# Start-up reordered so that edge-list setup interleaves with the first feature product, with paired source indices for the one-hot build

A Trainium2 kernel in raw Bass, reviewed for correctness before it was run.

## The reference

~~~python
import numpy as np
import jax
import jax.numpy as jnp
def _softmax(x, axis=-1):
    return jax.nn.softmax(x, axis=axis)
def _gelu(x):
    return jax.nn.gelu(x, approximate=True)
def _silu(x):
    return jax.nn.silu(x)
def _sigmoid(x):
    return jax.nn.sigmoid(x)
def _layernorm(x, axis=-1, eps=1e-05):
    m = jnp.mean(x, axis=axis, keepdims=True)
    v = jnp.var(x, axis=axis, keepdims=True)
    return (x - m) / jnp.sqrt(v + eps)
def _scatter_add(tgt, idx, src, axis=0):
    return tgt.at[idx].add(src)
def _segment_sum(src, seg, n):
    return jax.ops.segment_sum(src, seg, n)
kernel_name = 'mk_gnn_resnorm_d2_gnn_r16_efde8f'
def setup_inputs(seed: int=0):
    np.random.seed(seed)
    _w = jnp.asarray
    def _rec_inputs():
        import jax
        import jax.numpy as jnp
        _gk = jax.random.key(seed)
        x = -6.415e-05 + 1 * jax.random.normal(jax.random.fold_in(_gk, 1), (625, 1024), jnp.float32)
        src = jax.random.randint(jax.random.fold_in(_gk, 2), (20000,), 0, 625, jnp.int32)
        dst = jax.random.randint(jax.random.fold_in(_gk, 3), (20000,), 0, 625, jnp.int32)
        _o = jnp.argsort(dst, stable=True)
        src = src[_o]
        dst = dst[_o]
        edge_type_8 = jax.random.randint(jax.random.fold_in(_gk, 13), (20000,), 0, 8, jnp.int32)
        return (x, src, dst, edge_type_8)
    x, src, dst, edge_type_8 = _rec_inputs()
    def _L0_gnn_setup():
        import jax, jax.numpy as jnp
        import numpy as np
        NEG_SLOPE = 0.1
        EPS = 1e-05
        key = jax.random.key(seed)
        k1, k2, k3, k4, k5 = jax.random.split(key, 5)
        N, E, DIN, DOUT = (625, 10000, 1024, 1024)
        x = jax.random.normal(k1, (N, DIN), dtype=jnp.float32)
        W = jax.random.normal(k2, (DIN, DOUT), dtype=jnp.float32) * 0.02
        a = jax.random.normal(k3, (1, 2 * DOUT), dtype=jnp.float32) * 0.02
        src = jax.random.randint(k4, (E,), 0, N, dtype=jnp.int64)
        dst = jax.random.randint(k5, (E,), 0, N, dtype=jnp.int64)
        return {'x': x, 'W': W, 'a': a, 'src': src, 'dst': dst}
    _L0_gnn_all = _L0_gnn_setup()
    _L0_gnn_in = {k: v for k, v in _L0_gnn_all.items() if k in ('W', 'a')}
    del _L0_gnn_all
    def _L1_gnn_setup():
        import jax, jax.numpy as jnp
        import numpy as np
        N, D, R, E = (625, 1024, 8, 5000)
        def _rgcn(x, edge_index, edge_type, weight, root, bias):
            src, dst = (edge_index[0], edge_index[1])
            msgs = x[src]
            out = x @ root + bias
            n = x.shape[0]
            for r in range(weight.shape[0]):
                mask = (edge_type == r).astype(x.dtype)
                sums = jax.ops.segment_sum(msgs * mask[:, None], dst, num_segments=n)
                cnt = jax.ops.segment_sum(mask, dst, num_segments=n)
                mean = sums / jnp.maximum(cnt, 1.0)[:, None]
                out = out + mean @ weight[r]
            return out
        key = jax.random.key(seed)
        ks = jax.random.split(key, 8)
        s = 1.0 / np.sqrt(D)
        x = jax.random.normal(ks[0], (N, D), dtype=jnp.float32)
        edge_index = jax.random.randint(ks[1], (2, E), 0, N, dtype=jnp.int64)
        edge_type = jax.random.randint(ks[2], (E,), 0, R, dtype=jnp.int64)
        weight = jax.random.normal(ks[3], (R, D, D), dtype=jnp.float32) * s
        root = jax.random.normal(ks[4], (D, D), dtype=jnp.float32) * s
        bias = jnp.zeros((D,), dtype=jnp.float32)
        w_gate = jax.random.normal(ks[5], (2 * D, D), dtype=jnp.float32) * (1.0 / np.sqrt(2 * D))
        b_gate = jnp.zeros((D,), dtype=jnp.float32)
        return {'x': x, 'edge_index': edge_index, 'edge_type': edge_type, 'weight': weight, 'root': root, 'bias': bias, 'w_gate': w_gate, 'b_gate': b_gate}
    _L1_gnn_all = _L1_gnn_setup()
    _L1_gnn_in = {k: v for k, v in _L1_gnn_all.items() if k in ('weight', 'root', 'bias', 'w_gate', 'b_gate')}
    del _L1_gnn_all
    return {'x': x, 'src': src, 'dst': dst, 'edge_type_8': edge_type_8, 'L0_gnn_W': _L0_gnn_in['W'], 'L0_gnn_a': _L0_gnn_in['a'], 'L1_gnn_weight': _L1_gnn_in['weight'], 'L1_gnn_root': _L1_gnn_in['root'], 'L1_gnn_bias': _L1_gnn_in['bias'], 'L1_gnn_w_gate': _L1_gnn_in['w_gate'], 'L1_gnn_b_gate': _L1_gnn_in['b_gate']}
def reference(x, src, dst, edge_type_8, L0_gnn_W, L0_gnn_a, L1_gnn_weight, L1_gnn_root, L1_gnn_bias, L1_gnn_w_gate, L1_gnn_b_gate):
    import jax
    import jax.numpy as jnp
    def _L0_gnn_ref(x, W, a, src, dst):
        import jax, jax.numpy as jnp
        import numpy as np
        NEG_SLOPE = 0.1
        EPS = 1e-05
        N = x.shape[0]
        d = W.shape[1]
        h = x @ W
        a_l, a_r = (a[0, :d], a[0, d:])
        al = h @ a_l
        ar = h @ a_r
        e = jnp.exp(-jax.nn.leaky_relu(al[src] + ar[dst], negative_slope=NEG_SLOPE))
        rowsum = jax.ops.segment_sum(e, src, num_segments=N)
        h_prime = jax.ops.segment_sum(e[:, None] * h[dst], src, num_segments=N)
        h_prime = h_prime / (rowsum[:, None] + EPS)
        return jax.nn.elu(h_prime)
    def _L1_gnn_ref(x, edge_index, edge_type, weight, root, bias, w_gate, b_gate):
        import jax, jax.numpy as jnp
        import numpy as np
        N, D, R, E = (625, 1024, 8, 5000)
        def _rgcn(x, edge_index, edge_type, weight, root, bias):
            src, dst = (edge_index[0], edge_index[1])
            msgs = x[src]
            out = x @ root + bias
            n = x.shape[0]
            for r in range(weight.shape[0]):
                mask = (edge_type == r).astype(x.dtype)
                sums = jax.ops.segment_sum(msgs * mask[:, None], dst, num_segments=n)
                cnt = jax.ops.segment_sum(mask, dst, num_segments=n)
                mean = sums / jnp.maximum(cnt, 1.0)[:, None]
                out = out + mean @ weight[r]
            return out
        u = _rgcn(x, edge_index, edge_type, weight, root, bias)
        z = jnp.concatenate([u, x], axis=1) @ w_gate + b_gate
        h = jnp.tanh(u) * z + x * (1.0 - z)
        return h
    edge_index = jnp.stack([src, dst])
    x = _layernorm(x + _L0_gnn_ref(x, L0_gnn_W, L0_gnn_a, src, dst), axis=-1)
    x = _layernorm(x + _L1_gnn_ref(x, edge_index, edge_type_8, L1_gnn_weight, L1_gnn_root, L1_gnn_bias, L1_gnn_w_gate, L1_gnn_b_gate), axis=-1)
    return x
_drawn_inputs = setup_inputs
def setup_inputs(seed=0):
    import zlib
    import numpy as np
    out = dict(_drawn_inputs(seed))
    spreads = {'L1_gnn_bias': (0.0, 0.1), 'L1_gnn_b_gate': (0.0, 0.1)}
    factors = {}
    for name, (base, spread) in spreads.items():
        noise = np.random.default_rng([zlib.crc32(name.encode()), seed]).standard_normal(out[name].shape)
        drawn = base * np.exp(spread * noise) if base else spread * noise
        out[name] = jnp.asarray(drawn.astype(out[name].dtype))
    for name, factor in factors.items():
        out[name] = (out[name] * factor).astype(out[name].dtype)
    return out
~~~

## The kernel before

This version passed the check below.

Parts that the change does not touch are left out, as marked.

~~~python
import concourse.bass as bass
from concourse import mybir
from contextlib import ExitStack
def gat_rgcn_kernel(nc, dst_cols, src_cols, type_cols, dst_units, xT, x, weights, a, bias, b_gate, counts_dram, out):
    f32 = mybir.dt.float32
    f32r = mybir.dt.float32r
    bf16 = mybir.dt.bfloat16
    f16 = mybir.dt.float16
    i32 = mybir.dt.int32
    i16 = mybir.dt.int16
    ALU = mybir.AluOpType
    ACT = mybir.ActivationFunctionType
    X = mybir.AxisListType.X
    ds = bass.ds
    N, D = x.shape
    P = 128
    KT = D // P
    NT = -(-N // P)
    NP = NT * P
    H2 = D // 2
    R = counts_dram.shape[0]
    EPS = 1e-5
    SLOPE = 0.1
    FLT_MAX = 3.4028234e38
    TILES = dst_cols.shape[1]
    BODY = 5
    SLOT = [0, 1, 2, 0, 3]
    SLOTS = 1 + max(SLOT)
    SLOT_BEFORE = [max(b for b in range(2 * BODY) if b < s + BODY and SLOT[b % BODY] == SLOT[s]) % BODY for s in range(BODY)]
    ALL_TILES = -(-TILES // BODY) * BODY
    STARTS = ALL_TILES - BODY + 1
    LOOP_END = STARTS * (ALL_TILES // BODY)
    SUB = 2
    UNITS = dst_units.shape[0]
    WIN = P // R
    WINDOWS = NP // WIN
    PER = P // WIN
    CODES = NT * R
    SPLIT = NP // 2
    NE = N + N % 2
    NCOL = [(0, 320), (320, NE - 320)]
    PART_A = H2 // P
    RING = 4
    STEPS = R + 1
    ITEMS = 1 + 2 * KT
    GB = 3
    SUMS = 2 * KT
    def rows(t):
        return P if t < NT - 1 else N - P * (NT - 1)
    C_dram = nc.dram_tensor("C_dram", (R, NT, P, NP), f32, kind="Internal").ap()
    ctx = ExitStack()
    with ctx:
        def sem(name):
            return ctx.enter_context(nc.semaphore(name))
        def sb(name, shape, dt, where=ctx):
            return where.enter_context(nc.sbuf_tensor(name, shape, dt))
# ... lines 57 to 60 left out
        w_lo = [sb(f"w_lo{b}", [P, H2], f32r) for b in range(RING)]
        ident_r = sb("ident", [P, P], f32r)
        ones_r = sb("ones_r", [P, P], f32r)
        eps_col = sb("eps_col", [P, 1], f32)
# ... lines 65 to 76 left out
        dots = sb("dots", [P, 4 * NT], f32)
        key = sb("key", [P, ALL_TILES], f32)
        table = sb("table", [P, NP], f16)
        ident = ident_r[:, :].bitcast(f32)
        ones = ones_r[:, :].bitcast(f32)
        with ExitStack() as first:
            xT_raw = sb("xT_raw", [P, KT, N], f32, first)
# ... lines 84 to 89 left out
        def h_part(low, half, t, p=P):
            return h_parts[0:p, 2 * half + low, t, :]
        with ExitStack() as early:
            oh_s = sb("oh_s", [P, ALL_TILES * P], bf16, early)
            Cst = [None, sb("Cst1", [P, NT, R, P], f32r, early)]
            Cst[0] = sb("Cst0", [P, NT, R, P], f32r, early)
            lohi_row = sb("lohi_row", [1, WINDOWS], i32, early)
            zeros = sb("zeros", [P, P], bf16, early)
            with ExitStack() as setup:
                ints = sb("ints", [P, 3, TILES], i32, setup)
                src_tile = sb("src_tile", [P, TILES], i32, setup)
                src_in = sb("src_in", [P, TILES], i32, setup)
                src_h = sb("src_h", [P, ALL_TILES], f16, setup)
                code_f = sb("code_f", [P, TILES], f32, setup)
                iota_s = sb("iota_s", [P, P], f16, setup)
                part_col = sb("part_col", [P, 1], f32, setup)
                win_edge = sb("win_edge", [P, 2], f32, setup)
                lohi = sb("lohi", [WINDOWS, 8], f32, setup)
                units_i = sb("units_i", [UNITS, SUB * P], i32, setup)
                unit_mm = sb("unit_mm", [UNITS, 2, SUB], f32, setup)
                unit_diag = sb("unit_diag", [UNITS, 2, SUB, UNITS], f32, setup)
                iota_up = sb("iota_up", [P, SUB, UNITS], f32, setup)
                iota_down = sb("iota_down", [P, SUB, UNITS], f32, setup)
                iota_body = sb("iota_body", [P, ALL_TILES // BODY], f32, setup)
                reach = sb("reach", [WINDOWS, 2, SUB * UNITS], f32, setup)
            att16 = sb("att16", [P, NT, NP], i16, early)
            hot = sb("hot", [P, SLOTS * NP], bf16, early)
# ... lines 117 to 138 left out
        ps = ctx.enter_context(nc.psum_tensor("ps", [P, 8 * H2], f32))
        def bank(b, p=P, c0=0, c=H2):
            return ps[0:p, b * H2 + c0:b * H2 + c0 + c]
        def pair(b, p=P):
            return ps[0:p, 2 * b * H2:2 * (b + 1) * H2]
        def xw_bank(t):
            return t if t < NT - 1 else 7
        SUM_BANK = 7
# ... lines 147 to 230 left out
        SEG_Z = 2
        SEG_U = 4
        SEG_G = SEG_U + 2 * STEPS
# ... lines 234 to 242 left out
        Q = H2 // 2
        ALL = KT * NT
        SPREAD = 20
        def items(w):
            lo, hi = [ALL * v // SPREAD for v in (w, w + 1)] if w < SPREAD else (ALL, ALL)
            return [divmod(i, NT) for i in range(lo, hi)]
        SPLIT_AT = {RING - 1: 0, RING: 2, RING + 1: 5, RING + 2: 7, RING + 3: 10}
        DRAIN_FROM = SPREAD - 2
        AL_W = DRAIN_FROM + NT
        E_W, MULT_W = [], []
        for j in range(NT):
            E_W.append(max(AL_W + 2 + 2 * j, MULT_W[j - 2] + 3 if j >= 2 else 0))
            MULT_W.append(max(E_W[j] + 3, PER * j + 13))
        def hp_w(j, t):
            return MULT_W[j] + 3 + t if j < NT - 2 else WINDOWS
        PE_ENGINE, DVE_ENGINE = mybir.EngineType.PE, mybir.EngineType.DVE
        def window_range(engine, w):
            why = "a start and a count of passes over the edge list, worked out above"
            return nc.values_load(lohi_row[0:1, w:w + 1], engines=(engine,), min_val=0, max_val=LOOP_END - 1,
                                  skip_runtime_bounds_check_because=why)
        block = ctx.enter_context(nc.Block())
        @block.sync
        def _(sp):
            def load_chunk(n, k, at=None, first=False):
                if not first:
                    sp.wait_ge(w_lo_done, 8 * n + k - RING + 1)
# ... lines 269 to 272 left out
                    if k < KT - RING:
                        load_chunk(n, k + RING)
                    elif not last:
                        load_chunk(n + 1, k + RING - KT)
            def flush(j):
                sp.wait_ge(window_copied, PER * (j + 1) + 1)
                for m in range(NT):
                    sp.dma_start(C_dram[:, m, :, j * P:(j + 1) * P].rearrange("r p n -> p r n"),
                                 Cst[j % 2][:, m, :, :].bitcast(f32)).then_inc(flushed[j], 16)
            def load_counts(i):
                sp.dma_start(C_hi[:, :, :].bitcast(f32), C_dram[ds(i, 1), :, :, :].rearrange("o m p n -> p (o m) n"))\
                  .then_inc(c_here, 16)
            sp.dma_start(units_i[:, :], dst_units).then_inc(edges_here, 16)
            sp.dma_start(ints[:, 0, :], dst_cols).then_inc(edges_here, 16)
            sp.dma_start(ints[:, 1, :], src_cols).then_inc(edges_here, 16)
            sp.dma_start(ints[:, 2, :], type_cols).then_inc(edges_here, 16)
            for k in range(KT):
                if k < RING:
                    load_chunk(0, k, first=True)
                sp.dma_start(xT_raw[:, k, :], xT[k * P:(k + 1) * P, :]).then_inc(xT_here[k], 16)
            sp.dma_start(a_bc[:, :], a[0, :].partition_broadcast(P)).then_inc(a_here, 16)
            load_ahead(0)
            load_ahead(1)
            for j in range(NT - 1):
                flush(j)
            for j in range(NT - 1):
                sp.wait_ge(flushed[j], 16 * NT)
            sp.wait_ge(turned, 2 * (NT - 1))
            for t in range(NT):
                even = P if t < NT - 1 else rows(t) // 16 * 16
                sp.dma_start(u[0:even, t, :], x[t * P:t * P + even, :]).then_inc(x_here[t], 16)
                if even < rows(t):
                    sp.dma_start(u[even:rows(t), t, :], x[t * P + even:N, :]).then_inc(x_here[t], 16)
# ... lines 306 to 331 left out
            step_loads(R - 2, False)
            step_loads(R - 1, True)
            for n in range(SEG_U + 2 * R, SEG_G):
                load_ahead(n)
# ... lines 336 to 350 left out
        def _(pool):
            pool.iota(iota_i[:, :], pattern=[[1, CODES], [P // 2, WIN]], base=0, channel_multiplier=0).then_inc(pool_consts, 1)
            pool.iota(part_col[:, :], pattern=[[0, 1]], base=0, channel_multiplier=1,
                      allow_small_or_imprecise_dtypes=True).then_inc(pool_consts, 1)
            pool.iota(iota_s[:, :], pattern=[[1, P]], base=0, channel_multiplier=0,
                      allow_small_or_imprecise_dtypes=True).then_inc(pool_consts, 1)
            pool.iota(iota_up[:, :, :], pattern=[[1, SUB], [SUB, UNITS]], base=1, channel_multiplier=0,
                      allow_small_or_imprecise_dtypes=True).then_inc(pool_consts, 1)
            pool.iota(iota_down[:, :, :], pattern=[[-1, SUB], [-SUB, UNITS]], base=1000, channel_multiplier=0,
                      allow_small_or_imprecise_dtypes=True).then_inc(pool_consts, 1)
            pool.iota(iota_body[:, :], pattern=[[BODY, ALL_TILES // BODY]], base=0, channel_multiplier=0,
                      allow_small_or_imprecise_dtypes=True).then_inc(pool_consts, 1)
            def split_chunk(n, k):
                pool.wait_ge(w_hi_done, 8 * n + k + 1)
                pool.tensor_tensor(w_lo[k % RING][:, :], w_raw[k % RING][:, :], w_hi[k % RING][:, :].bitcast(f32),
                                   ALU.subtract).then_inc(w_lo_done, 1)
            def last_chunk(k):
                pool.wait_ge(last_hi_done, k + 1)
                pool.tensor_tensor(last_w(1, k), last_raw[k][:, :], last_w(0, k).bitcast(f32),
                                   ALU.subtract).then_inc(last_lo_done, 1)
            def split_ahead(n, last=False):
                for k in range(KT):
                    if k < KT - RING:
                        split_chunk(n, k + RING)
                    elif not last:
                        split_chunk(n + 1, k + RING - KT)
            pool.wait_ge(window_counted, WINDOWS)
            for k in range(RING):
                split_chunk(SEG_Z, k)
            for t in range(NT):
                pool.wait_ge(x1_hi_done, t + 1)
                pool.tensor_tensor(x1_lo[0:rows(t), t, :], u[0:rows(t), t, :], x1_hi[0:rows(t), t, :].bitcast(f32),
                                   ALU.subtract).then_inc(x1_lo_done, 1)
            split_ahead(SEG_Z)
            split_ahead(SEG_Z + 1)
# ... lines 386 to 408 left out
        def _(act):
# ... lines 410 to 506 left out
            def square(t):
                r = slice(0, rows(t))
                act.wait_ge(y_done, t + 1)
                nc.scalar.activation(et[t % 2][r, :], u[r, t, :], ACT.Square, bias=neg_mean[r, t:t + 1],
                                     accum_out=y_sq[r, t:t + 1]).then_inc(y_sq_done, 1)
            def std(t0, t1):
                act.wait_ge(y_sq_done, t1)
                nc.scalar.activation(rstd[:, t0:t1], y_sq[:, t0:t1], ACT.Sqrt, bias=eps_col[:, :], scale=1.0 / D).then_inc(std_done, 1)
            def x1T_high(t):
                act.wait_ge(x1T_ready, t + 1)
# ... lines 517 to 606 left out
        def _(dve):
            steps = [0]
            def step(ins):
                steps[0] += 1
                ins.then_inc(dve_step, 1)
                dve.wait_ge(dve_step, steps[0])
            v = nc.vector
            dve.sem_inc(u_drained, NT)
            dve.sem_inc(g_drained, ITEMS)
            v.memset(ones, 1.0)
            v.memset(zeros[:, :], 0.0)
            v.memset(eps_col[:, :], EPS)
            v.memset(mv[:, :, :], 1.0)
            v.memset(scale[0][:, :], 1.0)
            v.memset(src_h[:, :], 0.0)
            v.memset(key[:, :], -1.0)
            v.memset(y_sq[:, :], 1.0)
            step(v.memset(dots[:, :], 0.0))
            dve.wait_ge(pool_consts, 6)
            v.tensor_scalar(table[:, :], iota_i[:, :], 1.0 / (P // 2), None, ALU.mult)
            v.tensor_scalar(ident_r[:, :], iota_s[:, :], part_col[:, :], None, ALU.is_equal)
            v.tensor_scalar(win_edge[:, 0:1], part_col[:, :], float(WIN), None, ALU.mult)
            step(v.tensor_scalar(win_edge[:, 1:2], part_col[:, :], float(WIN), float(WIN - 1), ALU.mult, ALU.add))
            dve.wait_ge(edges_here, 64)
            tiles_i = units_i[:, :].rearrange("u (s e) -> u s e", s=SUB)
            v.tensor_reduce(unit_mm[:, 0, :], tiles_i, X, ALU.max)
            step(v.tensor_reduce(unit_mm[:, 1, :], tiles_i, X, ALU.min))
            for c in range(2):
                for h in range(SUB):
                    d = v.tensor_scalar(unit_diag[:, c, h, :], ident[0:UNITS, 0:UNITS], unit_mm[:, c, h:h + 1], None, ALU.mult)
            d.then_inc(units_diag_done, 1)
            v.tensor_scalar(src_in[:, :], ints[:, 1, :], P - 1, None, ALU.bitwise_and)
            step(v.tensor_scalar(src_tile[:, :], ints[:, 1, :], 7, None, ALU.arith_shift_right))
            v.tensor_copy(src_h[:, 0:TILES], src_in[:, :])
            step(v.scalar_tensor_tensor(code_f[:, :], src_tile[:, :], float(R), ints[:, 2, :], ALU.mult, ALU.add))
            step(v.scalar_tensor_tensor(key[:, 0:TILES], code_f[:, :], 1.0 / (P // 2), ints[:, 0, :], ALU.mult, ALU.add))
            dve.wait_ge(units_bcast, 1)
            step(v.scalar_tensor_tensor(reach[:, 0, :], ps[0:WINDOWS, 4 * H2:4 * H2 + SUB * UNITS], win_edge[0:WINDOWS, 0:1],
                                        iota_down[0:WINDOWS, :, :].rearrange("p s u -> p (s u)"), ALU.is_ge, ALU.mult))
            step(v.scalar_tensor_tensor(reach[:, 1, :], ps[0:WINDOWS, 5 * H2:5 * H2 + SUB * UNITS], win_edge[0:WINDOWS, 1:2],
                                        iota_up[0:WINDOWS, :, :].rearrange("p s u -> p (s u)"), ALU.is_le, ALU.mult))
            step(v.tensor_reduce(lohi[:, 0:2], reach[:, :, :], X, ALU.max))
            step(v.tensor_scalar(lohi[:, 2:3], lohi[:, 0:1], -1.0, 1000.0, ALU.mult, ALU.add))
            step(v.tensor_scalar(lohi[:, 3:4], lohi[:, 2:3], 1.0, lohi[:, 1:2], ALU.add, ALU.max))
            step(v.tensor_tensor(lohi[:, 4:5], lohi[:, 3:4], lohi[:, 2:3], ALU.subtract))
            step(v.tensor_scalar(reach[:, 0, 0:ALL_TILES // BODY], iota_body[0:WINDOWS, :], lohi[:, 4:5], None, ALU.is_lt))
            step(v.tensor_reduce(lohi[:, 5:6], reach[:, 0, 0:ALL_TILES // BODY], X, ALU.add))
            step(v.tensor_scalar(lohi[:, 7:8], lohi[:, 5:6], -float(BODY), float(ALL_TILES), ALU.mult, ALU.add))
            step(v.tensor_tensor(lohi[:, 6:7], lohi[:, 2:3], lohi[:, 7:8], ALU.min))
            step(v.tensor_scalar(lohi[:, 5:6], lohi[:, 5:6], -float(STARTS), float(LOOP_END), ALU.mult, ALU.add))
            v.tensor_tensor(lohi[:, 7:8], lohi[:, 5:6], lohi[:, 6:7], ALU.add).then_inc(lohi_done, 1)
            def split_low(n, k):
                dve.wait_ge(w_hi_done, 8 * n + k + 1)
                v.tensor_tensor(w_lo[k % RING][:, :], w_raw[k % RING][:, :], w_hi[k % RING][:, :].bitcast(f32),
                                ALU.subtract).then_inc(w_lo_done, 1)
            def one_hots(t0, t1):
                n = t1 - t0
                v.tensor_tensor(oh_s[:, t0 * P:t1 * P].rearrange("p (t s) -> p t s", s=P),
                                iota_s[:, :].unsqueeze(1).broadcast_to([P, n, P]),
                                src_h[:, t0:t1].unsqueeze(2).broadcast_to([P, n, P]), ALU.is_equal).then_inc(oh_done, 1)
            for k in range(KT):
                if k == 1:
                    dve.wait_ge(lohi_turned, 1)
                    v.tensor_copy(lohi_row[:, :], ps[0:1, 6 * H2:6 * H2 + WINDOWS]).then_inc(row_done, 1)
                dve.wait_ge(xT_hi_done, k + 1)
                v.tensor_tensor(M_lo[0][:, k, 0:N], xT_raw[:, k, :], M_hi[0][:, k, 0:N].bitcast(f32), ALU.subtract)\
                 .then_inc(xT_lo_done, 1)
                split_low(0, k)
                one_hots(ALL_TILES * k // KT, ALL_TILES * (k + 1) // KT)
            dve.wait_ge(row_done, 1)
            def low_h(t):
                r = slice(0, rows(t))
                dve.wait_ge(h_hi_done, t + 1)
                dve.wait_ge(u_drained, NT + t + 1)
                v.tensor_tensor(h_part(1, 0, t, rows(t)), h_raw[r, t, :], h_part(0, 0, t, rows(t)).bitcast(f32),
                                ALU.subtract).then_inc(h_lo_done, 1)
            def dot(half, lr, t, source, junk):
                r = slice(0, rows(t))
                at = (2 * half + lr) * NT + t
                v.scalar_tensor_tensor(junk[r, :], source, 1.0, a_bc[r, half * H2 + lr * D:half * H2 + lr * D + H2],
                                       ALU.mult, ALU.mult, accum_out=dots[r, at:at + 1]).then_inc(dot_done, 1)
            def drain_h(t):
                r = slice(0, rows(t))
                o = bank(xw_bank(t), rows(t))
                dve.wait_ge(h_hi_done, NT + t + 1)
                if t >= 1:
                    dve.wait_ge(dot_done, 2 * NT + 2 * t)
                for lr in range(2):
                    dot(1, lr, t, o, M_lo[0][:, lr, 0:H2])
                v.tensor_tensor(h_part(1, 1, t, rows(t)), o, h_part(0, 1, t, rows(t)).bitcast(f32),
                                ALU.subtract).then_inc(u_drained, 1)
            for k in range(RING - 1):
                split_low(1, k)
            def leaky(j):
                dve.wait_ge(sum_done, j + 1)
                v.scalar_tensor_tensor(tmp[j % 2][:, :], tmp[j % 2][:, :], SLOPE, tmp[j % 2][:, :], ALU.mult, ALU.max)\
                 .then_inc(leaky_done, 1)
            def att_mult(j):
                dve.wait_ge(exp_done, j + 1)
                dve.wait_ge(turned_read, 2 * j + 2)
                v.scalar_tensor_tensor(tmp[j % 2][:, :], tmp[j % 2][:, :], FLT_MAX, att16[:, j, :], ALU.min, ALU.mult)\
                 .then_inc(att_done, 1)
            def att_low(j):
                dve.wait_ge(attT_hi_done, j + 1)
                v.tensor_tensor(M_lo[0][:, j, :], tmp[j % 2][:, :], M_hi[0][:, j, :].bitcast(f32), ALU.subtract)\
                 .then_inc(attT_lo_done, 1)
            turn = dve.alloc_register("dve_turn")
            dve.reg_mov(turn, 0)
            for w in range(WINDOWS):
                first_pass = window_range(DVE_ENGINE, w)
                with dve.Fori(first_pass, LOOP_END, STARTS + BODY) as i:
                    dve.reg_add(turn, turn, 1)
                    n = dve.snap(turn, min_val=1, max_val=WINDOWS * ALL_TILES)
                    tile = dve.snap(i % STARTS)
                    for s in range(BODY):
                        dve.wait_ge(counted[SLOT_BEFORE[s]], n)
                        v.tensor_scalar(hot[:, SLOT[s] * NP:(SLOT[s] + 1) * NP], table[:, :], float(WIN * w),
                                        key[:, ds(tile + s, 1)], ALU.add, ALU.is_equal).then_inc(built[s], 1)
                for k in range(RING - 1, KT):
                    if w == SPLIT_AT[k] + 1:
                        split_low(1, k)
                if w < NT:
                    low_h(w)
                if NT <= w < 3 * NT:
                    t, lr = divmod(w - NT, 2)
                    if w == NT:
                        dve.wait_ge(a_here, 16)
                    else:
                        dve.wait_ge(dot_done, w - NT)
                    dot(0, lr, t, h_raw[0:rows(t), t, :], h_part(1, 1, NT - 1))
                if DRAIN_FROM <= w < DRAIN_FROM + NT:
# ... lines 738 to 740 left out
                if w == AL_W:
                    dve.wait_ge(dot_done, 4 * NT)
                    step(v.tensor_tensor(alr[:, :], dots[:, 0:2 * NT], dots[:, 2 * NT:4 * NT], ALU.add))
                    for t in range(NT):
                        d = v.tensor_scalar(diag[:, t * P:(t + 1) * P], ident, alr[:, t:t + 1], None, ALU.mult)
                    d.then_inc(diag_done, 1)
                for j in range(NT):
# ... lines 748 to 758 left out
            v.tensor_scalar(rowsum[:, :], bank(SUM_BANK, c=2 * NT).rearrange("p (t c) -> p t c", c=2)[:, :, 0],
                            EPS, None, ALU.add).then_inc(sums_read, 1)
            dve.wait_ge(sums_read, 1)
            v.reciprocal(rowsum[:, :], rowsum[:, :]).then_inc(rowsum_done, 1)
            def add_elu(t):
# ... lines 764 to 766 left out
                dve.wait_ge(hp_read, t + 1)
                step(v.scalar_tensor_tensor(gt[t % 2][r, :], et[t % 2][r, :], 1.0, gt[t % 2][r, :], ALU.min, ALU.add))
                step(v.scalar_tensor_tensor(u[r, t, :], gt[t % 2][r, :], -1.0, u[r, t, :], ALU.add, ALU.add,
                                            accum_out=y_sum[r, t:t + 1]))
                v.tensor_scalar(neg_mean[r, t:t + 1], y_sum[r, t:t + 1], -1.0 / D, None, ALU.mult).then_inc(y_done, 1)
            def normalize(t0, t1, batch):
                dve.wait_ge(std_done, batch)
                step(v.reciprocal(rstd[:, t0:t1], rstd[:, t0:t1]))
                for t in range(t0, t1):
                    r = slice(0, rows(t))
                    v.tensor_scalar(u[r, t, :], u[r, t, :], neg_mean[r, t:t + 1], rstd[r, t:t + 1], ALU.add, ALU.mult)\
                     .then_inc(x1_done, 1)
            def x1T_low(t):
                dve.wait_ge(x1T_hi_done, t + 1)
                v.tensor_tensor(M_lo[0][:, :, t * P:t * P + rows(t)],
                                pair(x1T_pair(t)).rearrange("p (k n) -> p k n", k=KT)[:, :, 0:rows(t)],
                                M_hi[0][:, :, t * P:t * P + rows(t)].bitcast(f32), ALU.subtract).then_inc(x1T_lo_done, 1)
            add_elu(0)
            add_elu(1)
# ... lines 786 to 797 left out
            for half in range(2):
                for t in range(NT):
                    r, c = slice(0, rows(t)), slice(half * H2, (half + 1) * H2)
                    dve.wait_ge(u_ready, NT * (SEG_Z + half) + t + 1)
                    v.tensor_tensor(z[r, t, c], bank(t, rows(t)), z[r, t, c], ALU.add).then_inc(u_drained, 1)
            dve.wait_ge(u_here, 16 * NT)
            def add_u(i, odd, half, t):
# ... lines 805 to 808 left out
                v.scalar_tensor_tensor(u[r, t, half * H2:(half + 1) * H2], bank(t, rows(t)), scale[odd][r, t:t + 1],
                                       u[r, t, half * H2:(half + 1) * H2], ALU.mult, ALU.add).then_inc(u_drained, 1)
            def invert(i, odd):
                dve.wait_ge(g_ready, ITEMS * i + 1)
                v.tensor_scalar(scale[1 - odd][:, :], bank(5, c=2 * NT).rearrange("p (t c) -> p t c", c=2)[:, :, 0],
                                1.0, None, ALU.max).then_inc(g_drained, 1)
                dve.wait_ge(g_drained, ITEMS * (i + 1) + 1)
                v.reciprocal(scale[1 - odd][:, :], scale[1 - odd][:, :]).then_inc(scale_ready, 1)
            def sum_low(i, odd, e):
                c0, cn = NCOL[e % 2]
                dve.wait_ge(sum_hi_done, SUMS * i + e + 1)
                v.tensor_tensor(M_lo[1 - odd][:, e // 2, c0:c0 + cn], bank(5 + (e + 1) % GB, c=cn),
                                M_hi[1 - odd][:, e // 2, c0:c0 + cn].bitcast(f32), ALU.subtract).then_inc(g_drained, 1)
            def step_work(i, odd):
                for half in range(2):
# ... lines 824 to 844 left out
            def minus_x(t):
                r = slice(0, rows(t))
                dve.wait_ge(tanh_done, t + 1)
                dve.wait_ge(xf_done, t + 1)
                step(v.tensor_tensor(u[r, t, :], u[r, t, :], xf[r, t, :], ALU.subtract))
            def gated(o, r, t, c):
                step(v.tensor_tensor(o, o, z[r, t, c], ALU.add))
                step(v.tensor_tensor(o, o, u[r, t, c], ALU.mult))
            def gate(t, half, from_bank):
                r, c = slice(0, rows(t)), slice(half * H2, (half + 1) * H2)
                dve.wait_ge(u_ready, NT * (SEG_G + half) + t + 1)
                o = bank(from_bank, rows(t))
                gated(o, r, t, c)
                v.scalar_tensor_tensor(u[r, t, c], xf[r, t, c], 2.0, o, ALU.mult, ALU.add,
                                       accum_out=h_sum[r, t, half:half + 1]).then_inc(u_drained, 1)
                dve.wait_ge(u_drained, NT * (SEG_G + half) + t + 1 + NT)
            quarters = stats[:, 0:2, :, :].rearrange("p a b s -> p (a b) s")
            def gate_quarter(q, from_bank, from_col):
# ... lines 863 to 867 left out
                gated(o, r, t, c)
                step(v.scalar_tensor_tensor(u[r, t, c], xf[r, t, c], 2.0, o, ALU.mult, ALU.add))
                step(v.bn_stats(quarters[r, q, :], u[r, t, c]))
            def normalized(t, mean, op):
                r = slice(0, rows(t))
                dve.wait_ge(std2_done, t + 1)
                step(v.reciprocal(rstd[r, t:t + 1], rstd[r, t:t + 1]))
                v.tensor_scalar(u[r, t, :], u[r, t, :], mean, rstd[r, t:t + 1], op, ALU.mult).then_inc(y2_done, 1)
            for t in range(NT):
                minus_x(t)
# ... lines 878 to 882 left out
            for t in range(NT - 1):
                r = slice(0, rows(t))
                gate(t, 1, last_bank(t))
                v.tensor_scalar(h_neg_mean[r, t:t + 1], h_sum[r, t, 1:2], h_sum[r, t, 0:1], -1.0 / D, ALU.add, ALU.mult)\
                 .then_inc(h_mean_done, 1)
                normalized(t, h_neg_mean[r, t:t + 1], ALU.add)
            r = slice(0, rows(NT - 1))
            for q in range(2, 4):
                gate_quarter(q, last_bank(NT - 1) + q - 2, 0)
            v.bn_aggr(mv[r, NT - 1, :], quarters[r, :, :]).then_inc(var_done, 1)
            normalized(NT - 1, mv[r, NT - 1, 0:1], ALU.subtract)
        @block.tensor
        def _(pe):
            mm = nc.tensor.matmul
            for s in range(BODY):
                if SLOT_BEFORE[s] >= s:
                    pe.sem_inc(counted[SLOT_BEFORE[s]], 1)
            pe.wait_ge(units_diag_done, 1)
            for c in range(2):
                last = mm(ps[0:WINDOWS, (4 + c) * H2:(4 + c) * H2 + SUB * UNITS], ones[0:UNITS, 0:WINDOWS],
                          unit_diag[:, c, :, :].rearrange("u s v -> u (s v)"), start=True, stop=True)
            last.then_inc(units_bcast, 1)
            pe.wait_ge(lohi_done, 1)
            mm(ps[0:1, 6 * H2:6 * H2 + WINDOWS], lohi[:, 7:8], ident[0:WINDOWS, 0:WINDOWS],
               start=True, stop=True).then_inc(lohi_turned, 1)
            def product_item(k, t, lhs_hi, lhs_lo, opens, closes_, to=None):
                c = slice(t * P, t * P + rows(t))
                o = bank(t if to is None else to, rows(t))
                mm(o, lhs_hi[:, k, c], w_hi[k % RING][:, :], start=opens, stop=False)
                mm(o, lhs_lo[:, k, c], w_hi[k % RING][:, :], start=False, stop=False)
                last = mm(o, lhs_hi[:, k, c], w_lo[k % RING][:, :], start=False, stop=closes_)
                if closes_:
                    last.then_inc(u_ready, 1)
                elif t == NT - 1:
                    last.then_inc(w_used, 1)
            def xw_item(half, k, t):
                if t == 0:
                    pe.wait_ge(w_lo_done, 8 * half + k + 1)
                    if half == 0:
                        pe.wait_ge(xT_lo_done, k + 1)
                if k == 0:
                    pe.wait_ge(u_drained, NT * half + t + 1)
                product_item(k, t, M_hi[0], M_lo[0], k == 0, k == KT - 1, to=xw_bank(t))
            for i in range(ALL):
                xw_item(0, *divmod(i, NT))
            def turn_counts(j, part, blocks=None):
                m0, m1 = turn_blocks(part)
                pe.wait_ge(window_copied, PER * (j + 1) + 1)
                if turn_bank(j, part) == 4:
                    pe.wait_ge(turned_read, 2 * j + part)
                for m in blocks or range(m0, m1):
                    for r in range(R):
                        last = mm(bank(turn_bank(j, part), c0=(m - m0) * P, c=P), Cst[j % 2][:, m, r, :], ident_r[:, :],
                                  start=r == 0, stop=r == R - 1)
                if m == m1 - 1:
                    last.then_inc(turned, 1)
            def att_h(t, d, half):
                c, k = slice(t * P, t * P + rows(t)), slice(0, rows(d))
                o = bank(2 * hp_pair(t) + half, rows(t))
                mm(o, M_hi[0][k, d, c], h_parts[k, 2 * half, d, :], start=d == 0, stop=False)
                mm(o, M_lo[0][k, d, c], h_parts[k, 2 * half, d, :], start=False, stop=False)
                return mm(o, M_hi[0][k, d, c], h_parts[k, 2 * half + 1, d, :], start=False, stop=d == NT - 1)
            def row_sums(d):
                k = slice(0, rows(d))
                for t in range(NT):
                    for m, att in enumerate((M_hi[0], M_lo[0])):
                        last = mm(bank(SUM_BANK, c0=2 * t, c=2), att[k, d, t * P:(t + 1) * P], ones_r[k, 0:2],
                                  start=d == 0 and t == 0 and m == 0, stop=d == NT - 1, skip_group_check=True)
                if d == NT - 1:
                    last.then_inc(sums_ready, 1)
            pe.wait_ge(row_done, 1)
            pe.wait_ge(oh_done, KT)
            turn = pe.alloc_register("pe_turn")
            pe.reg_mov(turn, 0)
            for w in range(WINDOWS):
                first_pass = window_range(PE_ENGINE, w)
                pe.wait_ge(window_copied, w + 1)
                for c in range(2):
                    mm(bank(5 + c, c=2), zeros[:, :], zeros[:, 0:2], start=True, stop=False, skip_group_check=True)
                with pe.Fori(first_pass, LOOP_END, STARTS + BODY) as i:
                    pe.reg_add(turn, turn, 1)
                    n = pe.snap(turn, min_val=1, max_val=WINDOWS * ALL_TILES)
                    edge = pe.snap((i % STARTS) * P)
                    for s in range(BODY):
                        pe.wait_ge(built[s], n)
                        for c in range(2):
                            last = mm(bank(5 + c, c=SPLIT), oh_s[:, ds(edge + s * P, P)],
                                      hot[:, SLOT[s] * NP + c * SPLIT:SLOT[s] * NP + (c + 1) * SPLIT],
                                      start=False, stop=False, skip_group_check=True)
                        last.then_inc(counted[s], 1)
                for c in range(2):
                    last = mm(bank(5 + c, c=2), zeros[:, :], zeros[:, 0:2], start=False, stop=True, skip_group_check=True)
                last.then_inc(window_counted, 1)
                for k, t in items(w):
                    xw_item(1, k, t)
                for j in range(NT - 1):
                    for ahead, part, blocks in ((8, 0, (0, 1)), (9, 0, (2, 3)), (11, 1, (4,))):
# ... lines 980 to 1003 left out
            E = NT - 1
# ... lines 1005 to 1010 left out
            row_sums(E - 1)
            pe.wait_ge(window_copied, WINDOWS + 1)
            for d in range(E):
                att_h(2, d, 1)
            pe.wait_ge(attT_lo_done, NT)
            row_sums(E)
            for t in range(NT):
# ... lines 1018 to 1030 left out
                if t == 3:
                    pe.wait_ge(hp_read, 2)
                    turn_x1(0)
                    turn_x1(1)
            def product(n, lhs_hi, lhs_lo, before, open_=True, close=True, sums_before=None):
                for k in range(KT):
                    pe.wait_ge(w_lo_done, 8 * n + k + 1)
# ... lines 1038 to 1137 left out
def kernel(**inputs):
# ... lines 1139 to 1168 left out
    args = [nc.dram_tensor(name, v.shape, mybir.dt.from_np(v.dtype), kind="ExternalInput").ap() for name, v in arrays.items()]
    counts = nc.dram_tensor("counts_dram", (relations, -(-n // 128), 128, 128 * -(-n // 128)), mybir.dt.int16, kind="Internal").ap()
    out = nc.dram_tensor("out", (n, d), mybir.dt.float32, kind="ExternalOutput").ap()
# ... lines 1172 to 1174 left out
~~~

## The change

The first x @ W product should start as soon as its first chunk arrives, so the edge-list DMAs, the per-window limits and their small matmuls move in between the product's chunks. Vector work is cut into `lows`, `unit_limits`, `edge_keys`, `window_limits` and `one_hots`, which are issued alternately so that TensorE has operands while the edge setup proceeds. `src_h` stores each source index twice, so both one-hot inputs have a unit-step innermost dimension of 16-bit pairs, the layout VectorE's faster mode needs. Two of the low-part splits for the second half of W move into the first two windows.

~~~diff
--- before.py
+++ after.py
@@ -98,9 +98,9 @@
             with ExitStack() as setup:
                 ints = sb("ints", [P, 3, TILES], i32, setup)
                 src_tile = sb("src_tile", [P, TILES], i32, setup)
                 src_in = sb("src_in", [P, TILES], i32, setup)
-                src_h = sb("src_h", [P, ALL_TILES], f16, setup)
+                src_h = sb("src_h", [P, ALL_TILES, 2], f16, setup)
                 code_f = sb("code_f", [P, TILES], f32, setup)
                 iota_s = sb("iota_s", [P, P], f16, setup)
                 part_col = sb("part_col", [P, 1], f32, setup)
                 win_edge = sb("win_edge", [P, 2], f32, setup)
@@ -281,16 +281,17 @@
                                  Cst[j % 2][:, m, :, :].bitcast(f32)).then_inc(flushed[j], 16)
             def load_counts(i):
                 sp.dma_start(C_hi[:, :, :].bitcast(f32), C_dram[ds(i, 1), :, :, :].rearrange("o m p n -> p (o m) n"))\
                   .then_inc(c_here, 16)
-            sp.dma_start(units_i[:, :], dst_units).then_inc(edges_here, 16)
-            sp.dma_start(ints[:, 0, :], dst_cols).then_inc(edges_here, 16)
-            sp.dma_start(ints[:, 1, :], src_cols).then_inc(edges_here, 16)
-            sp.dma_start(ints[:, 2, :], type_cols).then_inc(edges_here, 16)
             for k in range(KT):
                 if k < RING:
                     load_chunk(0, k, first=True)
                 sp.dma_start(xT_raw[:, k, :], xT[k * P:(k + 1) * P, :]).then_inc(xT_here[k], 16)
+                if k == 0:
+                    sp.dma_start(units_i[:, :], dst_units).then_inc(edges_here, 16)
+                    sp.dma_start(ints[:, 0, :], dst_cols).then_inc(edges_here, 16)
+                    sp.dma_start(ints[:, 1, :], src_cols).then_inc(edges_here, 16)
+                    sp.dma_start(ints[:, 2, :], type_cols).then_inc(edges_here, 16)
             sp.dma_start(a_bc[:, :], a[0, :].partition_broadcast(P)).then_inc(a_here, 16)
             load_ahead(0)
             load_ahead(1)
             for j in range(NT - 1):
@@ -617,63 +618,82 @@
             v.memset(zeros[:, :], 0.0)
             v.memset(eps_col[:, :], EPS)
             v.memset(mv[:, :, :], 1.0)
             v.memset(scale[0][:, :], 1.0)
-            v.memset(src_h[:, :], 0.0)
+            v.memset(src_h[:, :, :], 0.0)
             v.memset(key[:, :], -1.0)
             v.memset(y_sq[:, :], 1.0)
             step(v.memset(dots[:, :], 0.0))
             dve.wait_ge(pool_consts, 6)
             v.tensor_scalar(table[:, :], iota_i[:, :], 1.0 / (P // 2), None, ALU.mult)
             v.tensor_scalar(ident_r[:, :], iota_s[:, :], part_col[:, :], None, ALU.is_equal)
             v.tensor_scalar(win_edge[:, 0:1], part_col[:, :], float(WIN), None, ALU.mult)
             step(v.tensor_scalar(win_edge[:, 1:2], part_col[:, :], float(WIN), float(WIN - 1), ALU.mult, ALU.add))
-            dve.wait_ge(edges_here, 64)
-            tiles_i = units_i[:, :].rearrange("u (s e) -> u s e", s=SUB)
-            v.tensor_reduce(unit_mm[:, 0, :], tiles_i, X, ALU.max)
-            step(v.tensor_reduce(unit_mm[:, 1, :], tiles_i, X, ALU.min))
-            for c in range(2):
-                for h in range(SUB):
-                    d = v.tensor_scalar(unit_diag[:, c, h, :], ident[0:UNITS, 0:UNITS], unit_mm[:, c, h:h + 1], None, ALU.mult)
-            d.then_inc(units_diag_done, 1)
-            v.tensor_scalar(src_in[:, :], ints[:, 1, :], P - 1, None, ALU.bitwise_and)
-            step(v.tensor_scalar(src_tile[:, :], ints[:, 1, :], 7, None, ALU.arith_shift_right))
-            v.tensor_copy(src_h[:, 0:TILES], src_in[:, :])
-            step(v.scalar_tensor_tensor(code_f[:, :], src_tile[:, :], float(R), ints[:, 2, :], ALU.mult, ALU.add))
-            step(v.scalar_tensor_tensor(key[:, 0:TILES], code_f[:, :], 1.0 / (P // 2), ints[:, 0, :], ALU.mult, ALU.add))
-            dve.wait_ge(units_bcast, 1)
-            step(v.scalar_tensor_tensor(reach[:, 0, :], ps[0:WINDOWS, 4 * H2:4 * H2 + SUB * UNITS], win_edge[0:WINDOWS, 0:1],
-                                        iota_down[0:WINDOWS, :, :].rearrange("p s u -> p (s u)"), ALU.is_ge, ALU.mult))
-            step(v.scalar_tensor_tensor(reach[:, 1, :], ps[0:WINDOWS, 5 * H2:5 * H2 + SUB * UNITS], win_edge[0:WINDOWS, 1:2],
-                                        iota_up[0:WINDOWS, :, :].rearrange("p s u -> p (s u)"), ALU.is_le, ALU.mult))
-            step(v.tensor_reduce(lohi[:, 0:2], reach[:, :, :], X, ALU.max))
-            step(v.tensor_scalar(lohi[:, 2:3], lohi[:, 0:1], -1.0, 1000.0, ALU.mult, ALU.add))
-            step(v.tensor_scalar(lohi[:, 3:4], lohi[:, 2:3], 1.0, lohi[:, 1:2], ALU.add, ALU.max))
-            step(v.tensor_tensor(lohi[:, 4:5], lohi[:, 3:4], lohi[:, 2:3], ALU.subtract))
-            step(v.tensor_scalar(reach[:, 0, 0:ALL_TILES // BODY], iota_body[0:WINDOWS, :], lohi[:, 4:5], None, ALU.is_lt))
-            step(v.tensor_reduce(lohi[:, 5:6], reach[:, 0, 0:ALL_TILES // BODY], X, ALU.add))
-            step(v.tensor_scalar(lohi[:, 7:8], lohi[:, 5:6], -float(BODY), float(ALL_TILES), ALU.mult, ALU.add))
-            step(v.tensor_tensor(lohi[:, 6:7], lohi[:, 2:3], lohi[:, 7:8], ALU.min))
-            step(v.tensor_scalar(lohi[:, 5:6], lohi[:, 5:6], -float(STARTS), float(LOOP_END), ALU.mult, ALU.add))
-            v.tensor_tensor(lohi[:, 7:8], lohi[:, 5:6], lohi[:, 6:7], ALU.add).then_inc(lohi_done, 1)
             def split_low(n, k):
                 dve.wait_ge(w_hi_done, 8 * n + k + 1)
                 v.tensor_tensor(w_lo[k % RING][:, :], w_raw[k % RING][:, :], w_hi[k % RING][:, :].bitcast(f32),
                                 ALU.subtract).then_inc(w_lo_done, 1)
-            def one_hots(t0, t1):
+            def one_hots(c):
+                t0, t1 = ALL_TILES * c // KT, ALL_TILES * (c + 1) // KT
                 n = t1 - t0
-                v.tensor_tensor(oh_s[:, t0 * P:t1 * P].rearrange("p (t s) -> p t s", s=P),
-                                iota_s[:, :].unsqueeze(1).broadcast_to([P, n, P]),
-                                src_h[:, t0:t1].unsqueeze(2).broadcast_to([P, n, P]), ALU.is_equal).then_inc(oh_done, 1)
-            for k in range(KT):
-                if k == 1:
-                    dve.wait_ge(lohi_turned, 1)
-                    v.tensor_copy(lohi_row[:, :], ps[0:1, 6 * H2:6 * H2 + WINDOWS]).then_inc(row_done, 1)
+                v.tensor_tensor(oh_s[:, t0 * P:t1 * P].rearrange("p (t a b) -> p t a b", a=P // 2, b=2),
+                                iota_s[:, :].rearrange("p (a b) -> p a b", b=2).unsqueeze(1).broadcast_to([P, n, P // 2, 2]),
+                                src_h[:, t0:t1, :].unsqueeze(2).broadcast_to([P, n, P // 2, 2]), ALU.is_equal).then_inc(oh_done, 1)
+            def lows(k):
                 dve.wait_ge(xT_hi_done, k + 1)
                 v.tensor_tensor(M_lo[0][:, k, 0:N], xT_raw[:, k, :], M_hi[0][:, k, 0:N].bitcast(f32), ALU.subtract)\
                  .then_inc(xT_lo_done, 1)
                 split_low(0, k)
-                one_hots(ALL_TILES * k // KT, ALL_TILES * (k + 1) // KT)
+            def unit_limits():
+                dve.wait_ge(edges_here, 64)
+                tiles_i = units_i[:, :].rearrange("u (s e) -> u s e", s=SUB)
+                v.tensor_reduce(unit_mm[:, 0, :], tiles_i, X, ALU.max)
+                step(v.tensor_reduce(unit_mm[:, 1, :], tiles_i, X, ALU.min))
+                for c in range(2):
+                    for h in range(SUB):
+                        d = v.tensor_scalar(unit_diag[:, c, h, :], ident[0:UNITS, 0:UNITS], unit_mm[:, c, h:h + 1], None, ALU.mult)
+                d.then_inc(units_diag_done, 1)
+            def edge_keys():
+                v.tensor_scalar(src_in[:, :], ints[:, 1, :], P - 1, None, ALU.bitwise_and)
+                step(v.tensor_scalar(src_tile[:, :], ints[:, 1, :], 7, None, ALU.arith_shift_right))
+                v.tensor_copy(src_h[:, 0:TILES, :], src_in[:, :].unsqueeze(2).broadcast_to([P, TILES, 2]))
+                step(v.scalar_tensor_tensor(code_f[:, :], src_tile[:, :], float(R), ints[:, 2, :], ALU.mult, ALU.add))
+                step(v.scalar_tensor_tensor(key[:, 0:TILES], code_f[:, :], 1.0 / (P // 2), ints[:, 0, :], ALU.mult, ALU.add))
+            def window_limits():
+                dve.wait_ge(units_bcast, 1)
+                step(v.scalar_tensor_tensor(reach[:, 0, :], ps[0:WINDOWS, 4 * H2:4 * H2 + SUB * UNITS], win_edge[0:WINDOWS, 0:1],
+                                            iota_down[0:WINDOWS, :, :].rearrange("p s u -> p (s u)"), ALU.is_ge, ALU.mult))
+                step(v.scalar_tensor_tensor(reach[:, 1, :], ps[0:WINDOWS, 5 * H2:5 * H2 + SUB * UNITS], win_edge[0:WINDOWS, 1:2],
+                                            iota_up[0:WINDOWS, :, :].rearrange("p s u -> p (s u)"), ALU.is_le, ALU.mult))
+                step(v.tensor_reduce(lohi[:, 0:2], reach[:, :, :], X, ALU.max))
+                step(v.tensor_scalar(lohi[:, 2:3], lohi[:, 0:1], -1.0, 1000.0, ALU.mult, ALU.add))
+                step(v.tensor_scalar(lohi[:, 3:4], lohi[:, 2:3], 1.0, lohi[:, 1:2], ALU.add, ALU.max))
+                step(v.tensor_tensor(lohi[:, 4:5], lohi[:, 3:4], lohi[:, 2:3], ALU.subtract))
+                step(v.tensor_scalar(reach[:, 0, 0:ALL_TILES // BODY], iota_body[0:WINDOWS, :], lohi[:, 4:5], None, ALU.is_lt))
+                step(v.tensor_reduce(lohi[:, 5:6], reach[:, 0, 0:ALL_TILES // BODY], X, ALU.add))
+                step(v.tensor_scalar(lohi[:, 7:8], lohi[:, 5:6], -float(BODY), float(ALL_TILES), ALU.mult, ALU.add))
+                step(v.tensor_tensor(lohi[:, 6:7], lohi[:, 2:3], lohi[:, 7:8], ALU.min))
+                step(v.tensor_scalar(lohi[:, 5:6], lohi[:, 5:6], -float(STARTS), float(LOOP_END), ALU.mult, ALU.add))
+                v.tensor_tensor(lohi[:, 7:8], lohi[:, 5:6], lohi[:, 6:7], ALU.add).then_inc(lohi_done, 1)
+            lows(0)
+            unit_limits()
+            lows(1)
+            edge_keys()
+            lows(2)
+            one_hots(0)
+            lows(3)
+            window_limits()
+            lows(4)
+            one_hots(1)
+            lows(5)
+            one_hots(2)
+            lows(6)
+            dve.wait_ge(lohi_turned, 1)
+            v.tensor_copy(lohi_row[:, :], ps[0:1, 6 * H2:6 * H2 + WINDOWS]).then_inc(row_done, 1)
+            one_hots(3)
+            lows(7)
+            for c in range(4, KT):
+                one_hots(c)
             dve.wait_ge(row_done, 1)
             def low_h(t):
                 r = slice(0, rows(t))
                 dve.wait_ge(h_hi_done, t + 1)
@@ -694,10 +714,9 @@
                 for lr in range(2):
                     dot(1, lr, t, o, M_lo[0][:, lr, 0:H2])
                 v.tensor_tensor(h_part(1, 1, t, rows(t)), o, h_part(0, 1, t, rows(t)).bitcast(f32),
                                 ALU.subtract).then_inc(u_drained, 1)
-            for k in range(RING - 1):
-                split_low(1, k)
+            split_low(1, 0)
             def leaky(j):
                 dve.wait_ge(sum_done, j + 1)
                 v.scalar_tensor_tensor(tmp[j % 2][:, :], tmp[j % 2][:, :], SLOPE, tmp[j % 2][:, :], ALU.mult, ALU.max)\
                  .then_inc(leaky_done, 1)
@@ -721,8 +740,10 @@
                     for s in range(BODY):
                         dve.wait_ge(counted[SLOT_BEFORE[s]], n)
                         v.tensor_scalar(hot[:, SLOT[s] * NP:(SLOT[s] + 1) * NP], table[:, :], float(WIN * w),
                                         key[:, ds(tile + s, 1)], ALU.add, ALU.is_equal).then_inc(built[s], 1)
+                if w < RING - 2:
+                    split_low(1, w + 1)
                 for k in range(RING - 1, KT):
                     if w == SPLIT_AT[k] + 1:
                         split_low(1, k)
                 if w < NT:
@@ -896,16 +917,8 @@
             mm = nc.tensor.matmul
             for s in range(BODY):
                 if SLOT_BEFORE[s] >= s:
                     pe.sem_inc(counted[SLOT_BEFORE[s]], 1)
-            pe.wait_ge(units_diag_done, 1)
-            for c in range(2):
-                last = mm(ps[0:WINDOWS, (4 + c) * H2:(4 + c) * H2 + SUB * UNITS], ones[0:UNITS, 0:WINDOWS],
-                          unit_diag[:, c, :, :].rearrange("u s v -> u (s v)"), start=True, stop=True)
-            last.then_inc(units_bcast, 1)
-            pe.wait_ge(lohi_done, 1)
-            mm(ps[0:1, 6 * H2:6 * H2 + WINDOWS], lohi[:, 7:8], ident[0:WINDOWS, 0:WINDOWS],
-               start=True, stop=True).then_inc(lohi_turned, 1)
             def product_item(k, t, lhs_hi, lhs_lo, opens, closes_, to=None):
                 c = slice(t * P, t * P + rows(t))
                 o = bank(t if to is None else to, rows(t))
                 mm(o, lhs_hi[:, k, c], w_hi[k % RING][:, :], start=opens, stop=False)
@@ -922,10 +935,23 @@
                         pe.wait_ge(xT_lo_done, k + 1)
                 if k == 0:
                     pe.wait_ge(u_drained, NT * half + t + 1)
                 product_item(k, t, M_hi[0], M_lo[0], k == 0, k == KT - 1, to=xw_bank(t))
-            for i in range(ALL):
-                xw_item(0, *divmod(i, NT))
+            def chunk_items(*ks):
+                for k in ks:
+                    for t in range(NT):
+                        xw_item(0, k, t)
+            chunk_items(0)
+            pe.wait_ge(units_diag_done, 1)
+            for c in range(2):
+                last = mm(ps[0:WINDOWS, (4 + c) * H2:(4 + c) * H2 + SUB * UNITS], ones[0:UNITS, 0:WINDOWS],
+                          unit_diag[:, c, :, :].rearrange("u s v -> u (s v)"), start=True, stop=True)
+            last.then_inc(units_bcast, 1)
+            chunk_items(1, 2, 3, 4, 5)
+            pe.wait_ge(lohi_done, 1)
+            mm(ps[0:1, 6 * H2:6 * H2 + WINDOWS], lohi[:, 7:8], ident[0:WINDOWS, 0:WINDOWS],
+               start=True, stop=True).then_inc(lohi_turned, 1)
+            chunk_items(6, 7)
             def turn_counts(j, part, blocks=None):
                 m0, m1 = turn_blocks(part)
                 pe.wait_ge(window_copied, PER * (j + 1) + 1)
                 if turn_bank(j, part) == 4:
~~~

## The check

The check is the build for the chip, then a run in the instruction-level simulator with its race detector on. The run must end, and the outputs must be finite and agree with the reference within bounds. The ways it can end:

A. it passes
B. a data race: two accesses to the same memory (SBUF, PSUM or DRAM) that nothing orders, a PSUM bank conflict among them
C. a semaphore race: a wait that different increments can meet, or an increment or clear that is not ordered with a wait and can change what the wait sees
D. deadlock or hang: instructions wait on each other for ever, whether the build finds the cycle, the simulator stops, or the run times out
E. NaN or inf turns up in an output or on the way
F. wrong values: finite, but they differ from the reference by more than the check allows
G. a read of memory that was never written or still holds another tile's data, or an access out of bounds
H. the build refuses the kernel: no space, an operand or instruction that the hardware rules do not allow, or a check of the builder such as low-precision accumulation
I. the chip stops the program with an error

## The review, before the run

Sizes: N=625, so NT=5, NP=640, KT=8, WIN=16, WINDOWS=40, RING=4, and ALL_TILES is 160 for about 157 edge tiles.

**Deadlock between VectorE and TensorE (highest risk).**
- PE runs `chunk_items(0)`, which needs only `lows(0)` and the initial `dve.sem_inc(u_drained, NT)`. It then waits for `units_diag_done`, which `unit_limits` raises right after `lows(0)`.
- DVE waits for `units_bcast` in `window_limits`, after `lows(3)`. PE raises it after chunk 0.
- `lows(4)` rewrites ring slot 0 and so needs chunk 0 consumed. `lows(5)`, `lows(6)` and `lows(7)` need chunks 1, 2 and 3. PE reaches these without `lohi_done`, because the `lohi` matmul comes after chunks 1 to 5.
- PE's chunk 5 needs `lows(5)`, which DVE issues before its `lohi_turned` wait. That wait follows `lows(6)`. `lohi_done` comes at the end of `window_limits`, before `lows(4)`. No cycle.
- SP's edge DMAs follow the first xT chunk with no wait before them, since the first four weight loads use `first=True`.

**Second-half splits.** `split_low(1, 0)` runs before the windows, k=1 after window 0, k=2 after window 1, and k=3 still at window 1 behind k=2. The `w_lo_done` order is preserved. PE takes two items per window (40/20), so it first needs k=1 (count 10) at w=2 and k=2 (count 11) at w=5. SP's load of (1,5) waits for count 10, reached in window 0. The ACT side is not shown. These high parts had to be available before the windows in the old version, so DVE's later request adds no cycle.

**PSUM.** `xw_bank` gives banks 0–3 and 7; the broadcasts use 4 and 5, the turned limits 6. A `start=True` there clears no open product group, since the Trainium skill's PSUM page limits the clear to the output's bank. DVE reads 4, 5 and 6 while PE writes only the other banks. Window matmuls reuse 5 and 6 after PE has passed `lohi_done` and `pe.wait_ge(row_done, 1)`.

**Same-engine dependencies.** `unit_mm`, `src_in`, `src_tile`, `code_f`, `key` and the `lohi` chain keep their `step` waits. The copy into `src_h` is followed by two steps before `one_hots(0)`. The memset of `src_h` is covered by the earlier step on `dots`. `ints` is read after the `edges_here` wait of 64, the total of four DMAs.

**Counts.** `one_hots` runs for c=0..3 and then 4..7, giving eight increments for `pe.wait_ge(oh_done, KT)`. `lows` runs exactly once for each of 0..7.

**Memory reuse.** `att16` and `hot` take the space of `setup`. `src_h` grows from 320 to 640 bytes, making `setup` about 9.7 KB against 6400 + 5120 = 11520 bytes, so the peak does not grow. The external readers, PE on `unit_diag` and on `lohi`, have finished through `units_bcast` and `lohi_turned` before DVE writes `hot`. PE cannot begin counting until all one-hots are done.

**Shapes and values.** Each one-hot chunk is [128, 20, 64, 2]. Output strides are 128, 2, 1; iota strides 0, 2, 1; `src_h` strides 2, 0, 1. Element (t, a, b) compares 2a+b with the source of tile t, as before. Indices below 128 are exact in fp16. Padding stays zero in `src_h` and −1 in `key`.

**Least trusted place.** The `one_hots` operands now have three free dimensions. The skill's VectorE operand page lists a `s3s3d3_tt` layout of three 3-D patterns, and the SBUF page carries partitions separately from the element steps. Three free dimensions should therefore fit. The unseen ACT sequence is the other residue, but no new dependency on it appears.

A 0.89, B 0.03, C 0.01, D 0.03, E 0.005, F 0.01, G 0.005, H 0.02, I 0.00

Forecast: A

## The result

The version passed the check. It also gave the right result on a Trainium2 chip.

## Which parts matter

Each of these was run through the same check:

- the change without its part at lines 285 to 293 (from `sp.dma_start(units_i[:, :], dst_units).then_inc(edges_here, 16)`) of the kernel before: passed the check
- the change without its part at lines 662 to 675 (from `def one_hots(t0, t1):`) of the kernel before: was refused by the build ("ValueError: Cannot broadcast to fewer dimensions /   line 1151, in kernel: gat_rgcn_kernel(nc, *args, counts, out) /   line 607, in gat_rgcn_kernel: @block.vector")
- the change without its part at lines 900 to 927 (from `pe.wait_ge(units_diag_done, 1)`) of the kernel before: passed the check

## Why

**TensorE and VectorE now wait on each other in the middle of the first product.** TensorE runs `chunk_items(0)`, then `pe.wait_ge(units_diag_done, 1)`, the broadcasts, chunks 1 to 5, `pe.wait_ge(lohi_done, 1)`, the turning matmul, and chunks 6 and 7. VectorE runs `lows(0)`, `unit_limits()`, `lows(1)`, and so on.

- Chunk 0 needs only `lows(0)` and the `dve.sem_inc(u_drained, NT)` at VectorE's start. `unit_limits()` follows `lows(0)` with no wait on TensorE, so `units_diag_done` arrives.
- The ring has four slots. By that reuse, `lows(4)` to `lows(7)` depend on chunks 0 to 3 being consumed. `window_limits()` stands before `lows(4)` and raises `lohi_done`; its own wait, `units_bcast`, is met right after chunk 0.
- VectorE waits on `lohi_turned` after `lows(6)`. TensorE raises it after chunk 5, which needs `lows(5)`, already behind VectorE.

A small slip would close a cycle. If the turning matmul stood after chunk 7, TensorE would wait in chunk 7 for `lows(7)`, while VectorE, still before `lows(7)`, would wait for `lohi_turned`. Not run.

The run that kept the old TensorE order also passed. There TensorE does both small matmul steps before chunk 0. VectorE still reaches `lohi_done`, because everything through `window_limits()` uses only the first four slots. So this VectorE order works with either TensorE order, and the TensorE reorder is not needed for correctness.

**PSUM.** `xw_bank` returns 0 to 3 and 7, and the broadcasts and the turned limits use 4, 5 and 6. A `start=True` in the middle of the product therefore lands in no bank with an open sum. The Trainium skill's "PSUM — Partial Sum Buffer" limits that clear to the output's 2 KiB bank. The same small matmuls sent to bank 0 would have let the next product matmul overwrite its partial sum in the quadrants they write. Not run. Banks 5 and 6 are reused by the window counts only after `lohi_done` and `pe.wait_ge(row_done, 1)`.

**Paired sources.** `src_h` is `[P, ALL_TILES, 2]`, and the copy fills both members from `src_in[:, :].unsqueeze(2).broadcast_to([P, TILES, 2])`. Element (t, a, b) compares 2a+b with the source of tile t, as before. Had only member 0 been filled, odd lanes would compare with 0 and every odd in-tile source would lose its edges. Not run.

The declaration and its reader must change together. With the old `one_hots` and loop put back, the build refused with "Cannot broadcast to fewer dimensions". That run stopped at the shape, so it says nothing about the VectorE order. The full version built, so the operands with three free dimensions are accepted.

**Edge DMAs.** Four increments of 16 meet `dve.wait_ge(edges_here, 64)`, the full total, so the wait does not depend on the order in which they land. Both places tried stand before the first `load_ahead`; the run with the old DMA order passed.

**Later splits.** `w_lo_done` reaches 9 before the windows, 10 after window 0, and 11 then 12 in window 1. TensorE takes two items a window and asks for 10 at w=2, 11 at w=5 and 12 at w=7. SP's load of chunk (1, 5) needs 10.

**Reused memory.** `hot` and `att16` are allocated after `setup` closes. Before writing `hot`, VectorE has passed `units_bcast` and `lohi_turned`, which cover TensorE's reads of `unit_diag` and `lohi`.

**Not settled.** No run shows timing, so neither an earlier start nor a faster one-hot build is demonstrated. The ScalarE sequence that feeds `w_hi_done` and `xT_hi_done` is among the lines left out; that it closes no cycle rests on the passing runs.

## On a chip

The version also gave the right result on a Trainium2 chip, so correctness there rests on that run and not on the simulator alone. Speed stays open: the Trainium skill's "VectorE: DVE Perf Modes" describes a 16-bit, unit-step mode that the paired layout suits, but nothing shown measures it.

## The review in hindsight

The forecast of A was right. The step that decided it was the walk through both engines in code order: chunk 0 needs nothing from VectorE past `lows(0)`, `lohi_done` comes "before `lows(4)`", and chunk 5 needs `lows(5)`, "which DVE issues before its `lohi_turned` wait". That covers both new waits inside the product, and the run with the old TensorE order, which also passed, fits the same trace.

The counts for the delayed splits, the bank list and the one-hot index check were worked with numbers and hold.

The least trusted place was the operand with three free dimensions, argued with "should therefore fit". The layout name alone did not prove it, and the review rightly left a small chance for H; the build settled it.

The review did not say that the new `src_h` shape and `one_hots` stand or fall together; the refused build shows one side of this, the new shape with the old reader. That does not affect the forecast.

## What to carry to other kernels

When waits between two engines move into the middle of a ring-buffered product, list both engines' steps in order, mark which ring slot each step needs free, and check that every signal is raised before its raiser needs anything that the waiter does only after that wait. Check that a small `start=True` matmul placed inside an open accumulation uses a bank that no open sum occupies in the quadrants it writes. When a buffer gains a dimension, change every reader with it: here a reader left in the old shape was refused by the build.
